# A change to a kernel

A Trainium2 kernel in Tile. Each change is traced through the code before it is run; then its result is given, and at the end why.

## The inputs

From the reference program:

~~~python
kernel_name = 'mk_flamingo_gated_d1_seqx_r4_ea8c8d'
~~~

The reference program's inputs, by name, type and shape:

~~~text
x: float32 [8, 256, 1024]
ctx_4096: float32 [8, 256, 1024]
g_xattn: float32 [1]
g_ffn: float32 [1]
L0_ffn_rmsnorm_weight: float32 [1024]
L0_ffn_Wg: float32 [2752, 1024]
L0_ffn_Wu: float32 [2752, 1024]
L0_ffn_Wd: float32 [1024, 2752]
~~~

## The kernel

This version passes the check below.

~~~python
from contextlib import ExitStack
import numpy as np
import concourse.bass as bass
import concourse.tile as tile
from concourse import mybir
from concourse.masks import make_identity
from concourse._compat import with_exitstack
F32 = mybir.dt.float32
F16 = mybir.dt.float16
BF16 = mybir.dt.bfloat16
AF = mybir.ActivationFunctionType
ALU = mybir.AluOpType
AX = mybir.AxisListType
P = 128
B, L, D, I = 8, 256, 1024, 2752
HC = 512
NU = B * D // HC
NIT = 22
IPAD = NIT * P
NT = B * L // P
MAGIC = 12582912.0
NEG = -3.0e38
QMAX = 127.0
CHUNKS = [(c, min(512, I - c)) for c in range(0, I, 512)]
NCH = len(CHUNKS)
LOW = 10 ** 6
C_FQ, C_FK, C_V, C_W0, C_W1, C_I, C_O = 0, 512, 1024, 1280, 1536, 1792, 2304
C_N = 2304 + 3 * 128
def dft_constants():
    n = 256
    f = np.arange(128)[:, None]
    l = np.arange(n)[None, :]
    ang = 2 * np.pi * ((f * l) % n) / n
    co, si = np.cos(ang), np.sin(ang)
    alt = (-1.0) ** np.arange(n)
    fq = np.concatenate([co, -si])
    fq[0] = alt
    fk = fq.copy()
    fk[128] = 1.0
    fk[128, 255] -= 256.0
    fv = np.concatenate([co[:, :128] + np.outer(co[:, 255], alt[:128]),
                         -si[:, :128] - np.outer(si[:, 255], alt[:128])])
    fv[:, 127] -= fv.sum(1)
    fw0 = np.concatenate([co[:, :128], -si[:, :128]])
    fw1 = fw0.copy()
    fw0[128] = alt[:128]
    w = np.full((128, 1), 2.0 / n)
    w[0] = 1.0 / n
    ir, ii = co * w, -si * w
    ir[0] = alt / n
    o_re, o0_im, o1_im = co[:, :128] * w, -si[:, :128] * w, -si[:, :128] * w
    o0_im[0] = -alt[:128] / n
    two = lambda m: np.concatenate([m.T[:128], m.T[128:]], axis=1)
    t = np.concatenate([two(fq), two(fk), fv.T, fw0.T, fw1.T, ir, ii, o_re, o0_im, o1_im], axis=1)
    assert t.shape == (128, C_N)
    return np.ascontiguousarray(t.astype(np.float32))
@with_exitstack
def gated_block(ctx: ExitStack, tc: tile.TileContext, x, ctxt, g_x, g_f, w_rms, wg, wu, wd, cst, out):
    nc = tc.nc
    PS = bass.MemoryType.PSUM
    keep = ctx.enter_context(tc.tile_pool(name="keep", bufs=1))
    dram = ctx.enter_context(tc.tile_pool(name="dram", bufs=1, space=bass.MemoryType.DRAM))
    x1_d = [dram.tile([L, D], F32, name=f"x1_d{b}") for b in range(B)]
    wuq_d = [dram.tile([n, D], F16, name=f"wuq_d{j}") for j, (_, n) in enumerate(CHUNKS)]
    wdq_d = [dram.tile([P, IPAD], F16, name=f"wdq_d{j}") for j in range(D // P)]
    wsgu_d = dram.tile([2 * NIT, P], F32, name="wsgu_d")
    wsd_d = dram.tile([D // P, P], F32, name="wsd_d")
    wgT = keep.tile([P, 8, I], F16, name="wgT")
    tgx = keep.tile([P, 1], F32, name="tgx")
    tgf = keep.tile([P, 1], F32, name="tgf")
    negmag = keep.tile([P, 1], F32, name="negmag")
    posmag = keep.tile([P, 1], F32, name="posmag")
    nmean2 = keep.tile([P, NT], F32, name="nmean2")
    sq2 = keep.tile([P, NT], F32, name="sq2")
    a2 = keep.tile([P, NT], F32, name="a2")
    ws_gu = keep.tile([P, 2 * NIT], F32, name="ws_gu")
    ws_d = keep.tile([P, D // P], F32, name="ws_d")
    g0 = keep.tile([P, 2], F32, name="g0")
    nc.gpsimd.dma_start(g0[:, 0:1], g_x.partition_broadcast(P))
    nc.gpsimd.dma_start(g0[:, 1:2], g_f.partition_broadcast(P))
    nc.vector.memset(negmag, -MAGIC)
    nc.vector.memset(posmag, MAGIC)
    nc.vector.memset(ws_gu, 1.0)
    nc.scalar.activation(tgx, g0[:, 0:1], AF.Tanh)
    nc.scalar.activation(tgf, g0[:, 1:2], AF.Tanh)
    tc.keep_in_program_order(nc.scalar.preload_act_table_set("natural_log_exp_and_others"))
    def at(p, fn, *a):
        tc.cur_priority = p
        return fn(*a)
    def absmax(dst, t):
        nc.vector.tensor_reduce(dst, t, AX.X, ALU.max, apply_absolute_value=True)
    ph1 = ExitStack()
    pool = lambda n, b, **k: ph1.enter_context(tc.tile_pool(name=n, bufs=b, **k))
    pk = pool("pk", 2)
    pq = pool("pq", 1)
    pp = pool("pp", 2)
    pS = pool("pS", 3)
    pt = pool("pt", 4)
    px = pool("px", 3)
    pY = pool("pY", 2)
    p1 = pool("p1", 1)
    st = pool("st", 3)
    sq = pool("sq", 2)
    sx = pool("sx", 4)
    sm = pool("sm", 3)
    cp = pool("cp", 1)
    psA = pool("psA", 2, space=PS)
    psC = pool("psC", 2, space=PS)
    psW = pool("psW", 2, space=PS)
    psO = pool("psO", 2, space=PS)
    ct = cp.tile([P, C_N], F32, name="ct")
    ident = cp.tile([P, P], F32, name="ident")
    zrow = cp.tile([1, HC], F32, name="zrow")
    last = cp.tile([P, D], BF16, name="last")
    pick = cp.tile([P, B], BF16, name="pick")
    def col(base, k, n=128):
        return ct[:, base + k * n: base + (k + 1) * n]
    def mm(ps, pairs):
        for n, (lhsT, rhs) in enumerate(pairs):
            nc.tensor.matmul(ps, lhsT, rhs, start=(n == 0), stop=(n == len(pairs) - 1))
    def rsqrt_cols(v, n, tag, bufs=2):
        lv = sm.tile([P, n], F32, tag=tag + "l", name=tag + "l", bufs=bufs)
        nc.scalar.activation(lv, v, AF.Ln)
        r = sm.tile([P, n], F32, tag=tag + "r", name=tag + "r", bufs=bufs)
        nc.scalar.activation(r, lv, AF.Exp, scale=-0.5)
        t = sm.tile([P, n], F32, tag=tag + "t", name=tag + "t", bufs=bufs)
        nc.vector.tensor_tensor(t, r, r, ALU.mult)
        nc.vector.tensor_tensor(t, t, v, ALU.mult)
        nc.vector.tensor_scalar(t, t, -0.5, 1.5, ALU.mult, ALU.add)
        nc.vector.tensor_tensor(r, r, t, ALU.mult)
        return r
    def constants():
        nc.sync.dma_start(ct[:, :C_V], cst[:, :C_V])
        nc.sync.dma_start(ct[:, C_V:], cst[:, C_V:])
        make_identity(nc, ident)
        nc.vector.memset(zrow, 0.0)
    def last_rows():
        v = pt.tile([P, 2, HC], F32, tag="t", name="v")
        r = pt.tile([P, 2, HC], F32, tag="t", name="r")
        v, r = (t.rearrange("p a b -> p (a b)") for t in (v, r))
        h = p1.tile([P, D], BF16, tag="junk", name="h")
        nc.gpsimd.memset(v, 0.0)
        nc.gpsimd.memset(last, 0.0)
        for j in range(3):
            nc.sync.dma_start(v[32 * j:32 * j + B], ctxt[:, L - 1, :])
        nc.vector.tensor_tensor(pick, ident[:, 0:B], ident[:, 32:32 + B], ALU.add)
        nc.vector.tensor_tensor(pick, pick, ident[:, 64:64 + B], ALU.add)
        nc.scalar.copy(h, v)
        nc.gpsimd.tensor_copy(last[0:32], h[0:32])
        nc.gpsimd.tensor_tensor(r, v, h, ALU.subtract)
        nc.scalar.copy(last[32:64], r[32:64])
        nc.scalar.copy(h, r)
        nc.gpsimd.tensor_tensor(r, r, h, ALU.subtract)
        nc.scalar.copy(last[64:96], r[64:96])
    def scales(am, rows, n, w):
        nc.vector.tensor_scalar(w, am[:rows, 0:n], 1.0 / QMAX, 1e-8, ALU.mult, ALU.max)
        r = sm.tile([P, 2], F32, tag="wr", name="wr")
        nc.vector.reciprocal(r[:rows, 0:n], w)
        return r
    def quantise(dst, src, r, rows):
        nc.scalar.activation(src, src, AF.Identity, bias=posmag[:rows], scale=r)
        nc.scalar.activation(dst, src, AF.Identity, bias=negmag[:rows])
    def prep_gu(it):
        rows = min(P, I - it * P)
        am = sm.tile([P, 4], F32, tag="wam", name="wam")
        nats = []
        for j, src in enumerate((wg, wu)):
            nat = st.tile([P, D], F32, tag="nat", name="nat")
            nc.sync.dma_start(nat[:rows], src[it * P: it * P + rows, :])
            absmax(am[:rows, j:j + 1], nat[:rows])
            nats.append(nat)
        r = scales(am, rows, 2, ws_gu[:rows, it:it + NIT + 1:NIT])
        for j, nat in enumerate(nats):
            q16 = sq.tile([P, D], F16, tag="q16", name="q16")
            quantise(q16[:rows], nat[:rows], r[:rows, j:j + 1], rows)
            if j:
                nc.sync.dma_start(wuq_d[it // 4][it % 4 * P: it % 4 * P + rows, :], q16[:rows])
            else:
                nc.sync.dma_start_transpose(wgT[:, :, it * P: it * P + rows], q16[:rows])
    def prep_d(dt):
        parts, cols = [], []
        for c0 in range(0, I, D):
            n = min(D, I - c0)
            nat = st.tile([P, D], F32, tag="nat", name="natd")
            nc.sync.dma_start(nat[:, :n], wd[dt * P:(dt + 1) * P, c0:c0 + n])
            parts.append(nat[:, :n])
            cols.append((c0, n))
        am = sm.tile([P, 4], F32, tag="wam", name="wamd")
        for j, t in enumerate(parts):
            absmax(am[:, j + 1:j + 2], t)
        nc.vector.tensor_reduce(am[:, 0:1], am[:, 1:1 + len(parts)], AX.X, ALU.max)
        r = scales(am, P, 1, ws_d[:, dt:dt + 1])[:, 0:1]
        for t, (c0, n) in zip(parts, cols):
            q16 = sq.tile([P, D], F16, tag="q16", name="q16d")
            quantise(q16[:, :n], t, r, P)
            m = n
            if c0 + n == I:
                m = IPAD - c0
                nc.vector.memset(q16[:, n:m], 0.0)
            nc.sync.dma_start(wdq_d[dt][:, c0:c0 + m], q16[:, :m])
    def rows_of(src, n, dst):
        ps = psO.tile([P, HC], F32, tag="o", name="wsp")
        nc.tensor.transpose(ps[:n, :P], src, ident)
        t = sm.tile([P, P], F32, tag="wsT", name="wsT", bufs=1)
        nc.vector.tensor_copy(t[:n], ps[:n, :P])
        nc.sync.dma_start(dst, t[:n])
    def load_batch(b):
        xt = px.tile([P, 2, D], F32, tag="xt", name="xt")
        nc.sync.dma_start(xt, x[b].rearrange("(t p) c -> p t c", p=P))
        mv = sm.tile([P, 2, 2], F32, tag="mv", name="mv")
        junk = p1.tile([P, D], F16, tag="junk", name="junk")
        nm = sm.tile([P, 2], F32, tag="nm", name="nm")
        for t in range(2):
            nc.scalar.activation(junk, xt[:, t], AF.Identity, accum_out=mv[:, 0, t:t + 1])
        nc.vector.tensor_scalar(nm, mv[:, 0], -1.0 / D, None, ALU.mult)
        for t in range(2):
            nc.scalar.activation(junk, xt[:, t], AF.Square, bias=nm[:, t:t + 1], accum_out=mv[:, 1, t:t + 1])
        v = sm.tile([P, 2], F32, tag="var", name="var")
        nc.vector.tensor_scalar(v, mv[:, 1], 1.0 / D, 1e-5, ALU.mult, ALU.add)
        r = rsqrt_cols(v, 2, "ln1")
        s1 = sx.tile([P, 2, 2], F32, tag="s1", name="s1")
        return dict(xt=xt, nm=nm, r=r, s1=s1)
    def load_half(u):
        c0 = u["h"] * HC
        kt = pk.tile([P, 2, HC], F32, tag="kt", name="kt")
        nc.sync.dma_start(kt, ctxt[u["b"], :, c0:c0 + HC].rearrange("(t p) c -> p t c", p=P))
        u.update(kt=kt)
    def twice(ap):
        return ap.unsqueeze(1).to_broadcast([P, 2, HC])
    def prod(u, v, eng=None):
        t = pt.tile([P, 2, HC], F32, tag="t", name="t")
        (eng or nc.vector).tensor_tensor(t, twice(u), v, ALU.mult)
        return t
    def comb(dst, a, b_, op):
        nc.gpsimd.tensor_tensor(dst, a, b_, op)
    def spectra(u):
        c0 = u["h"] * HC
        xt, kt = u["xt"], u["kt"]
        q = pq.tile([P, 2, HC], F32, tag="q", name="q")
        for t in range(2):
            nc.gpsimd.tensor_scalar(q[:, t], xt[:, t, c0:c0 + HC], u["nm"][:, t:t + 1], u["r"][:, t:t + 1], ALU.add, ALU.mult)
        S = pS.tile([P, 3, HC], F32, tag="S", name="S")
        V = pS.tile([P, 2, HC], F32, tag="V", name="V")
        for blk in range(2):
            ps = psA.tile([P, HC], F32, tag="a", name="kf")
            mm(ps, [(col(C_FK, 2 * t + blk), kt[:, t]) for t in range(2)])
            nc.scalar.copy(S[:, blk], ps)
        nc.sync.dma_start(S[1:P, 2], S[1:P, 0])
        nc.sync.dma_start(S[0:1, 2], S[0:1, 1])
        for blk in range(2):
            ps = psA.tile([P, HC], F32, tag="a", name="vf")
            mm(ps, [(col(C_V, blk), kt[:, 1])])
            nc.scalar.copy(V[:, blk], ps)
        ts = []
        for blk in range(2):
            ps = psA.tile([P, HC], F32, tag="a", name="qf")
            mm(ps, [(col(C_FQ, 2 * t + blk), q[:, t]) for t in range(2)])
            ts.append(prod(ps, S[:, 0:2]))
        PP = pp.tile([P, 2, HC], F32, tag="PP", name="PP")
        comb(PP[:, 0], ts[0][:, 0], ts[1][:, 1], ALU.add)
        comb(PP[:, 1], ts[1][:, 0], ts[0][:, 1], ALU.subtract)
        nc.sync.dma_start(S[0:1, 1], zrow)
        u.update(S=S, V=V, PP=PP)
    def select(u):
        W = pp.tile([P, 4, 256], F32, tag="W", name="W")
        for c in range(0, 4, 2):
            select_pair(u["PP"], c, W[:, c:c + 2])
        u.update(W=W)
    def select_pair(PP, c, W):
        ps = psC.tile([P, 2, 256], F32, tag="c", name="corr")
        mxs = sm.tile([P, 2, 24], F32, tag="mxs", name="mxs")
        nc.gpsimd.memset(mxs, NEG)
        for j in range(2):
            mm(ps[:, j], [(PP[:, k, (c + j) * P:(c + j + 1) * P], ct[:, C_I + 256 * k:C_I + 256 * k + 256]) for k in range(2)])
        for j in range(2):
            r1 = pp.tile([P, 256], F32, tag="r1", name="r1")
            nc.vector.max(mxs[:, j, 0:8], ps[:, j])
            nc.vector.match_replace(r1, mxs[:, j, 0:8], ps[:, j], NEG)
            nc.vector.max(mxs[:, j, 13:21], r1)
            nc.vector.match_replace(W[:, j], mxs[:, j, 8:16], r1, NEG)
        e = sm.tile([P, 2, 16], F32, tag="e", name="e")
        nc.vector.tensor_tensor(e, mxs[:, :, 0:16], mxs[:, :, 0:1].to_broadcast([P, 2, 16]), ALU.subtract)
        nc.scalar.activation(e, e, AF.Exp)
        s = sm.tile([P, 2], F32, tag="s", name="s")
        nc.vector.tensor_reduce(s, e, AX.X, ALU.add)
        nc.scalar.activation(s, s, AF.Ln)
        nb = sm.tile([P, 2], F32, tag="nb", name="nb")
        nc.vector.scalar_tensor_tensor(nb, s, -1.0, mxs[:, :, 0], ALU.mult, ALU.subtract)
        E = pp.tile([P, 2, 256], F32, tag="E", name="E")
        for j in range(2):
            nc.scalar.activation(E[:, j], ps[:, j], AF.Exp, bias=nb[:, j:j + 1])
        nc.vector.scalar_tensor_tensor(W, W, -1.0e38, E, ALU.is_le, ALU.mult)
    def transpose_w(u):
        WT = p1.tile([P, 2, HC], F32, tag="WT", name="WT")
        for j in range(2):
            ps = psO.tile([P, HC], F32, tag="o", name="wt")
            for c in range(4):
                nc.tensor.transpose(ps[:, c * P:(c + 1) * P], u["W"][:, c, j * P:(j + 1) * P], ident)
            nc.scalar.copy(WT[:, j], ps)
        u.update(WT=WT)
    def aggregate(u):
        WT, S, V = u["WT"], u["S"], u["V"]
        Y0 = pY.tile([P, 2, HC], F32, tag="Y0", name="Y0")
        Y1 = pY.tile([P, 2, HC], F32, tag="Y1", name="Y1")
        def wf(base, j, blk):
            ps = psW.tile([P, HC], F32, tag="w", name="wf")
            mm(ps, [(col(base, blk), WT[:, j])])
            return ps
        w0r = wf(C_W0, 0, 0)
        a = prod(w0r, V)
        c = prod(w0r, S[:, 1:3])
        w0i = wf(C_W0, 0, 1)
        b_ = prod(w0i, V)
        comb(Y1[:, 0], a[:, 0], b_[:, 1], ALU.add)
        comb(Y1[:, 1], a[:, 1], b_[:, 0], ALU.subtract)
        d = prod(w0i, S[:, 0:2])
        comb(Y0[:, 0], c[:, 1], d[:, 1], ALU.add)
        comb(Y0[:, 1], c[:, 0], d[:, 0], ALU.subtract)
        w1s = p1.tile([P, HC], F32, tag="w1s", name="w1s")
        nc.scalar.copy(w1s, wf(C_W1, 1, 0))
        e = prod(w1s, V, nc.gpsimd)
        comb(Y0, Y0, e, ALU.add)
        f = prod(wf(C_W1, 1, 1), V)
        comb(Y0[:, 0], Y0[:, 0], f[:, 1], ALU.add)
        comb(Y0[:, 1], Y0[:, 1], f[:, 0], ALU.subtract)
        u.update(Y=(Y0, Y1))
    def inverse(u):
        c0 = u["h"] * HC
        for t in (1, 0):
            Y = u["Y"][t]
            ps = psO.tile([P, HC], F32, tag="o", name="o")
            mm(ps, [(pick[:, u["b"]:u["b"] + 1].to_broadcast([P, P]), last[:, c0:c0 + HC]),
                    (col(C_O, 0), Y[:, 0]), (col(C_O, 1 + t), Y[:, 1])])
            xs = u["xt"][:, t, c0:c0 + HC]
            nc.vector.scalar_tensor_tensor(xs, ps, tgx, xs, ALU.mult, ALU.add, accum_out=u["s1"][:, t, u["h"]:u["h"] + 1])
        if u["h"]:
            finish(u["b"], u["xt"], u["s1"])
            if u["b"] in (5, 7):
                norm2(0 if u["b"] == 5 else 6, u["b"] + 1)
    def finish(b, xt, s1):
        nc.sync.dma_start(x1_d[b].rearrange("(t p) c -> p t c", p=P), xt)
        nm = nmean2[:, 2 * b:2 * b + 2]
        nc.vector.tensor_tensor(nm, s1[:, :, 0], s1[:, :, 1], ALU.add)
        nc.vector.tensor_scalar(nm, nm, -1.0 / D, None, ALU.mult)
        junk = p1.tile([P, D], F16, tag="junk", name="junk")
        for t in range(2):
            nc.scalar.activation(junk, xt[:, t], AF.Square, bias=nm[:, t:t + 1], accum_out=sq2[:, 2 * b + t:2 * b + t + 1])
    def norm2(b0, b1):
        n = 2 * (b1 - b0)
        ss = sq2[:, 2 * b0:2 * b1]
        v = sm.tile([P, n], F32, tag=f"v2{n}", name="v2", bufs=1)
        nc.vector.tensor_scalar(v, ss, 1.0 / D, 1e-5, ALU.mult, ALU.add)
        r = rsqrt_cols(v, n, f"ln2{n}", 1)
        u = sm.tile([P, n], F32, tag=f"u2{n}", name="u2", bufs=1)
        nc.vector.tensor_tensor(u, r, r, ALU.mult)
        nc.vector.tensor_tensor(u, u, ss, ALU.mult)
        nc.vector.tensor_scalar(u, u, 1.0 / D, 1e-6, ALU.mult, ALU.add)
        r2 = rsqrt_cols(u, n, f"ln3{n}", 1)
        nc.vector.tensor_tensor(a2[:, 2 * b0:2 * b1], r, r2, ALU.mult)
    units = []
    def load(n):
        if n < NU:
            b, h = divmod(n, 2)
            u = dict(b=b, h=h)
            u.update(load_batch(b) if h == 0 else {k: units[-1][k] for k in ("xt", "nm", "r", "s1")})
            load_half(u)
            units.append(u)
    def pri(n, stage):
        return 10000 + 10000 * n + 2000 * stage
    load(0)
    constants()
    load(1)
    last_rows()
    for it in range(NIT):
        at(LOW + 1000 * it, prep_gu, it)
    for dt in range(D // P):
        at(LOW + 100000 + 1000 * dt, prep_d, dt)
    for n in range(NU + 3):
        for k, stage, fn in ((2, 2, transpose_w), (3, 3, inverse), (2, 2, aggregate), (1, 1, select), (0, 0, spectra)):
            if 0 <= n - k < NU:
                at(pri(n - k, stage), fn, units[n - k])
        at(pri(n + 2, 0) - 1000, load, n + 2)
    tc.cur_priority = 2 * LOW
    rows_of(ws_gu, 2 * NIT, wsgu_d)
    rows_of(ws_d, D // P, wsd_d)
    ph1.close()
    pool = lambda n, b, **k: ctx.enter_context(tc.tile_pool(name=n, bufs=b, reuse_waits="tile", **k))
    f0 = pool("f0", 1)
    f3 = pool("f3", 3)
    f1 = pool("f1", 1)
    hp = pool("hp", 8)
    f2 = pool("f2", 2)
    fs = pool("fs", 3)
    wp = pool("wp", 1)
    psG = pool("psG", 3, space=PS)
    psU = pool("psU", 3, space=PS)
    psD = pool("psD", 2, space=PS)
    wr_b = f0.tile([P, D], F32, name="wr_b")
    xqT2 = [f0.tile([P, 8, P], F16, name=f"xqT{j}") for j in range(2)]
    wsg_b = f0.tile([P, I], F32, name="wsg_b")
    wsu_b = f0.tile([P, I], F32, name="wsu_b")
    wuT = [f1.tile([P, 8, n], F16, name=f"wuT{j}") for j, (_, n) in enumerate(CHUNKS)]
    wsd_b = wp.tile([P, D], F32, name="wsd_b")
    wdT = [wp.tile([P, NIT, 512], F16, name=f"wdT{j}") for j in range(2)]
    def ffn_load(tt):
        y = f0.tile([P, D], F32, tag="y", name="y")
        nc.sync.dma_start(y, x1_d[tt // 2][tt % 2 * P:(tt % 2 + 1) * P, :])
        return y
    def ffn_in(tt, y):
        nc.vector.scalar_tensor_tensor(y, y, nmean2[:, tt:tt + 1], wr_b, ALU.add, ALU.mult)
        am = fs.tile([P, 4], F32, tag="am", name="am")
        absmax(am[:, 0:1], y)
        nc.vector.tensor_tensor(am[:, 1:2], am[:, 0:1], a2[:, tt:tt + 1], ALU.mult)
        s = fs.tile([P, 1], F32, tag="s", name="s")
        nc.vector.tensor_scalar(s, am[:, 1:2], 1.0 / QMAX, 1e-8, ALU.mult, ALU.max)
        nc.vector.reciprocal(am[:, 2:3], s)
        nc.vector.tensor_tensor(am[:, 3:4], am[:, 2:3], a2[:, tt:tt + 1], ALU.mult)
        nc.scalar.activation(y, y, AF.Identity, bias=posmag, scale=am[:, 3:4])
        xq = f0.tile([P, D], F16, tag="xq", name="xq")
        nc.scalar.activation(xq, y, AF.Identity, bias=negmag)
        xqT = xqT2[tt % 2]
        nc.sync.dma_start_transpose(xqT, xq)
        return s, xqT
    def ffn_mid(tt, s, xqT, before, between):
        am = fs.tile([P, 8], F32, tag="hm", name="hm")
        hs = []
        for j, (c0, n) in enumerate(CHUNKS):
            pg = psG.tile([P, 512], F32, tag="g", name="pg")
            for k in range(8):
                nc.tensor.matmul(pg[:, :n], xqT[:, k], wgT[:, k, c0:c0 + n], start=(k == 0), stop=(k == 7))
            pu = psU.tile([P, 512], F32, tag="u", name="pu")
            for k in range(8):
                nc.tensor.matmul(pu[:, :n], xqT[:, k], wuT[j][:, k], start=(k == 0), stop=(k == 7))
            g = f3.tile([P, 512], F32, tag="g", name="g")
            nc.vector.tensor_tensor(g[:, :n], pg[:, :n], wsg_b[:, c0:c0 + n], ALU.mult)
            nc.scalar.activation(g[:, :n], g[:, :n], AF.Silu, scale=s)
            nc.gpsimd.tensor_tensor(g[:, :n], g[:, :n], wsu_b[:, c0:c0 + n], ALU.mult)
            h = hp.tile([P, 512], F32, tag="h", name="h")
            nc.vector.tensor_tensor(h[:, :n], pu[:, :n], g[:, :n], ALU.mult)
            absmax(am[:, j:j + 1], h[:, :n])
            hs.append(h)
            if before is not None:
                quant_h(before, 2 * j)
            if j in between:
                between[j]()
        sc = fs.tile([P, 4], F32, tag="sc", name="sc")
        nc.vector.tensor_reduce(sc[:, 0:1], am[:, 0:NCH], AX.X, ALU.max)
        nc.vector.tensor_tensor(sc[:, 0:1], sc[:, 0:1], s, ALU.mult)
        nc.vector.tensor_scalar(sc[:, 1:2], sc[:, 0:1], 1.0 / QMAX, 1e-8, ALU.mult, ALU.max)
        nc.vector.reciprocal(sc[:, 2:3], sc[:, 1:2])
        nc.vector.tensor_tensor(sc[:, 2:3], sc[:, 2:3], s, ALU.mult)
        nc.vector.tensor_tensor(sc[:, 3:4], sc[:, 1:2], tgf, ALU.mult)
        return dict(tt=tt, sc=sc, hs=hs)
    def quant_h(w, j0):
        for j in range(j0, min(j0 + 2, NCH)):
            if j == 0:
                w["q2"] = f1.tile([P, IPAD], F16, tag="q", name="q2")
                nc.gpsimd.memset(w["q2"][:, I:], 0.0)
            h, (c0, n) = w["hs"][j], CHUNKS[j]
            nc.scalar.activation(h[:, :n], h[:, :n], AF.Identity, bias=posmag, scale=w["sc"][:, 2:3])
            nc.vector.tensor_scalar(w["q2"][:, c0:c0 + n], h[:, :n], -MAGIC, None, ALU.add)
            if j == NCH - 1:
                w["q2T"] = f1.tile([P, NIT, P], F16, tag="q2T", name="q2T")
                nc.sync.dma_start_transpose(w["q2T"], w["q2"])
    def ffn_out(w):
        tt, sc, q2T = w["tt"], w["sc"], w["q2T"]
        for j in range(2):
            d0 = 512 * j
            xo = f2.tile([P, 512], F32, tag="xo", name="xo")
            nc.sync.dma_start(xo, x1_d[tt // 2][tt % 2 * P:(tt % 2 + 1) * P, d0:d0 + 512])
            ps = psD.tile([P, 512], F32, tag="d", name="pd")
            for k in range(NIT):
                m = min(P, I - k * P)
                nc.tensor.matmul(ps, q2T[:m, k], wdT[j][:m, k], start=(k == 0), stop=(k == NIT - 1))
            o = f3.tile([P, 512], F32, tag="g", name="o")
            nc.vector.scalar_tensor_tensor(o, ps, sc[:, 3:4], wsd_b[:, d0:d0 + 512], ALU.mult, ALU.mult)
            nc.gpsimd.tensor_tensor(xo, xo, o, ALU.add)
            nc.sync.dma_start(out[tt * P:(tt + 1) * P, d0:d0 + 512], xo)
    nc.sync.dma_start(wr_b, w_rms.partition_broadcast(P))
    nxt = [ffn_in(0, ffn_load(0))]
    flat = wsgu_d.rearrange("a b -> (a b)")
    nc.sync.dma_start(wsg_b, flat[0:I].partition_broadcast(P))
    nc.sync.dma_start(wsu_b, flat[IPAD:IPAD + I].partition_broadcast(P))
    for t, src in zip(wuT, wuq_d):
        nc.sync.dma_start_transpose(t, src)
    nc.sync.dma_start(wsd_b, wsd_d.rearrange("a b -> (a b)").partition_broadcast(P))
    for dt in range(D // P):
        nc.sync.dma_start_transpose(wdT[dt // 4][:, :, dt % 4 * P:(dt % 4 + 1) * P], wdq_d[dt])
    prev = None
    for tt in range(NT):
        cur = nxt.pop()
        between = {}
        if tt + 1 < NT:
            between = {1: lambda: nxt.append(ffn_load(tt + 1)), 3: lambda: nxt.append(ffn_in(tt + 1, nxt.pop()))}
        mid = ffn_mid(tt, *cur, prev, between)
        if prev is not None:
            ffn_out(prev)
        prev = mid
    for j in range(0, NCH, 2):
        quant_h(prev, j)
    ffn_out(prev)
_INS = ["x", "ctx_4096", "g_xattn", "g_ffn", "L0_ffn_rmsnorm_weight", "L0_ffn_Wg", "L0_ffn_Wu", "L0_ffn_Wd"]
def kernel(**inputs):
    import concourse.bacc as _bacc
    from concourse.bass_utils import run_bass_kernel_spmd as _run
    nc = _bacc.Bacc("TRN2", target_bir_lowering=False, num_devices=1)
    arrays, args = {}, []
    for name in _INS:
        a = np.ascontiguousarray(inputs[name])
        arrays[f"in_{name}_dram"] = a
        args.append(nc.dram_tensor(f"in_{name}_dram", a.shape, mybir.dt.from_np(a.dtype), kind="ExternalInput").ap())
    cst = dft_constants()
    arrays["dft_dram"] = cst
    args.append(nc.dram_tensor("dft_dram", cst.shape, F32, kind="ExternalInput").ap())
    o = nc.dram_tensor("out_0_dram", (B, L, D), F32, kind="ExternalOutput").ap()
    args.append(o.rearrange("b l d -> (b l) d"))
    with tile.TileContext(nc, schedule_with_timeline_sim=True) as tc:
        gated_block(tc, *args)
    r = _run(nc, [arrays], core_ids=[0])
    return r.results[0]["out_0_dram"]
~~~

## The check

Each version is built for the chip and then run in the instruction-level simulator with its race detector on. The run must end, and the outputs must be finite and agree with the reference within bounds. A version can fail by a data race, a semaphore race, a deadlock, NaN or inf, wrong values, a read of memory that it has not written, or a refusal by the build. The simulator fills memory that was never written with NaN and refuses most reads of bytes that still belong to an earlier tile. Tile gives a tile its slot at its first write; tiles of one tag take their slots in the order in which the code first writes them, while other ready work may be reordered; a deadlock over slots is found when the kernel is built.

## Change 1, to the kernel above

~~~diff
--- before.py
+++ after.py
@@ -24,23 +24,25 @@
 CHUNKS = [(c, min(512, I - c)) for c in range(0, I, 512)]
 NCH = len(CHUNKS)
 LOW = 10 ** 6
-C_FQ, C_FK, C_V, C_W0, C_W1, C_I, C_O = 0, 512, 1024, 1280, 1536, 1792, 2304
-C_N = 2304 + 3 * 128
+C_FQ, C_FK, C_V, C_W0, C_W1, C_I, C_O = 0, 256, 512, 768, 1024, 1280, 1792
+C_N = 1792 + 4 * 128
 def dft_constants():
     n = 256
     f = np.arange(128)[:, None]
     l = np.arange(n)[None, :]
     ang = 2 * np.pi * ((f * l) % n) / n
+    mid = np.pi * ((f * (2 * l + 1)) % (2 * n)) / n
     co, si = np.cos(ang), np.sin(ang)
+    cm, sm = np.cos(mid), np.sin(mid)
     alt = (-1.0) ** np.arange(n)
-    fq = np.concatenate([co, -si])
-    fq[0] = alt
-    fk = fq.copy()
-    fk[128] = 1.0
-    fk[128, 255] -= 256.0
-    fv = np.concatenate([co[:, :128] + np.outer(co[:, 255], alt[:128]),
-                         -si[:, :128] - np.outer(si[:, 255], alt[:128])])
+    fk = np.concatenate([cm[:, :128], -sm[:, :128]])
+    fk[128] = -alt[:128]
+    fq = fk.copy()
+    fq[0] = 0.0
+    fv = np.concatenate([cm[:, :128] + np.outer(cm[:, 255], alt[:128]),
+                         -sm[:, :128] - np.outer(sm[:, 255], alt[:128])])
     fv[:, 127] -= fv.sum(1)
+    fv = fv[:, ::-1]
     fw0 = np.concatenate([co[:, :128], -si[:, :128]])
     fw1 = fw0.copy()
     fw0[128] = alt[:128]
@@ -48,10 +50,11 @@
     w[0] = 1.0 / n
     ir, ii = co * w, -si * w
     ir[0] = alt / n
-    o_re, o0_im, o1_im = co[:, :128] * w, -si[:, :128] * w, -si[:, :128] * w
-    o0_im[0] = -alt[:128] / n
-    two = lambda m: np.concatenate([m.T[:128], m.T[128:]], axis=1)
-    t = np.concatenate([two(fq), two(fk), fv.T, fw0.T, fw1.T, ir, ii, o_re, o0_im, o1_im], axis=1)
+    o0_re, o0_im = cm[:, :128] * w, -sm[:, :128] * w
+    o1_re, o1_im = o0_re[:, ::-1], o0_im[:, ::-1].copy()
+    o0_im[0] = alt[:128] / n
+    o1_im[0] = 0.0
+    t = np.concatenate([fq.T, fk.T, fv.T, fw0.T, fw1.T, ir, ii, o0_re, o0_im, o1_re, o1_im], axis=1)
     assert t.shape == (128, C_N)
     return np.ascontiguousarray(t.astype(np.float32))
 @with_exitstack
@@ -95,7 +98,7 @@
     pq = pool("pq", 1)
     pp = pool("pp", 2)
     pS = pool("pS", 3)
-    pt = pool("pt", 4)
+    pt = pool("pt", 3)
     px = pool("px", 3)
     pY = pool("pY", 2)
     p1 = pool("p1", 1)
@@ -110,9 +113,9 @@
     psO = pool("psO", 2, space=PS)
     ct = cp.tile([P, C_N], F32, name="ct")
     ident = cp.tile([P, P], F32, name="ident")
-    zrow = cp.tile([1, HC], F32, name="zrow")
     last = cp.tile([P, D], BF16, name="last")
     pick = cp.tile([P, B], BF16, name="pick")
+    dc = cp.tile([P, B, P], BF16, name="dc")
     def col(base, k, n=128):
         return ct[:, base + k * n: base + (k + 1) * n]
     def mm(ps, pairs):
@@ -133,7 +136,7 @@
         nc.sync.dma_start(ct[:, :C_V], cst[:, :C_V])
         nc.sync.dma_start(ct[:, C_V:], cst[:, C_V:])
         make_identity(nc, ident)
-        nc.vector.memset(zrow, 0.0)
+        nc.gpsimd.memset(dc, 0.0)
     def last_rows():
         v = pt.tile([P, 2, HC], F32, tag="t", name="v")
         r = pt.tile([P, 2, HC], F32, tag="t", name="r")
@@ -145,6 +148,7 @@
             nc.sync.dma_start(v[32 * j:32 * j + B], ctxt[:, L - 1, :])
         nc.vector.tensor_tensor(pick, ident[:, 0:B], ident[:, 32:32 + B], ALU.add)
         nc.vector.tensor_tensor(pick, pick, ident[:, 64:64 + B], ALU.add)
+        nc.vector.tensor_scalar(dc[:, :, 0], pick, -256.0, None, ALU.mult)
         nc.scalar.copy(h, v)
         nc.gpsimd.tensor_copy(last[0:32], h[0:32])
         nc.gpsimd.tensor_tensor(r, v, h, ALU.subtract)
@@ -204,9 +208,15 @@
         t = sm.tile([P, P], F32, tag="wsT", name="wsT", bufs=1)
         nc.vector.tensor_copy(t[:n], ps[:n, :P])
         nc.sync.dma_start(dst, t[:n])
+    def load_halves(t, rows):
+        nc.sync.dma_start(t[:, 0], rows[:P])
+        nc.sync.dma_start(t[:, 1], rows[P:][::-1])
+    def fold(t):
+        nc.gpsimd.tensor_tensor(t[:, 2], t[:, 0], t[:, 1], ALU.add)
+        nc.gpsimd.tensor_tensor(t[:, 0], t[:, 0], t[:, 1], ALU.subtract)
     def load_batch(b):
         xt = px.tile([P, 2, D], F32, tag="xt", name="xt")
-        nc.sync.dma_start(xt, x[b].rearrange("(t p) c -> p t c", p=P))
+        load_halves(xt, x[b])
         mv = sm.tile([P, 2, 2], F32, tag="mv", name="mv")
         junk = p1.tile([P, D], F16, tag="junk", name="junk")
         nm = sm.tile([P, 2], F32, tag="nm", name="nm")
@@ -218,12 +228,13 @@
         v = sm.tile([P, 2], F32, tag="var", name="var")
         nc.vector.tensor_scalar(v, mv[:, 1], 1.0 / D, 1e-5, ALU.mult, ALU.add)
         r = rsqrt_cols(v, 2, "ln1")
+        nc.vector.tensor_tensor(nm, nm, r, ALU.mult)
         s1 = sx.tile([P, 2, 2], F32, tag="s1", name="s1")
         return dict(xt=xt, nm=nm, r=r, s1=s1)
     def load_half(u):
         c0 = u["h"] * HC
-        kt = pk.tile([P, 2, HC], F32, tag="kt", name="kt")
-        nc.sync.dma_start(kt, ctxt[u["b"], :, c0:c0 + HC].rearrange("(t p) c -> p t c", p=P))
+        kt = pk.tile([P, 3, HC], F32, tag="kt", name="kt")
+        load_halves(kt[:, 0:2], ctxt[u["b"], :, c0:c0 + HC])
         u.update(kt=kt)
     def twice(ap):
         return ap.unsqueeze(1).to_broadcast([P, 2, HC])
@@ -236,30 +247,33 @@
     def spectra(u):
         c0 = u["h"] * HC
         xt, kt = u["xt"], u["kt"]
-        q = pq.tile([P, 2, HC], F32, tag="q", name="q")
+        q = pq.tile([P, 3, HC], F32, tag="q", name="q")
         for t in range(2):
-            nc.gpsimd.tensor_scalar(q[:, t], xt[:, t, c0:c0 + HC], u["nm"][:, t:t + 1], u["r"][:, t:t + 1], ALU.add, ALU.mult)
+            nc.scalar.activation(q[:, t], xt[:, t, c0:c0 + HC], AF.Identity, bias=u["nm"][:, t:t + 1], scale=u["r"][:, t:t + 1])
         S = pS.tile([P, 3, HC], F32, tag="S", name="S")
         V = pS.tile([P, 2, HC], F32, tag="V", name="V")
-        for blk in range(2):
-            ps = psA.tile([P, HC], F32, tag="a", name="kf")
-            mm(ps, [(col(C_FK, 2 * t + blk), kt[:, t]) for t in range(2)])
-            nc.scalar.copy(S[:, blk], ps)
-        nc.sync.dma_start(S[1:P, 2], S[1:P, 0])
-        nc.sync.dma_start(S[0:1, 2], S[0:1, 1])
         for blk in range(2):
             ps = psA.tile([P, HC], F32, tag="a", name="vf")
             mm(ps, [(col(C_V, blk), kt[:, 1])])
             nc.scalar.copy(V[:, blk], ps)
+        fold(kt)
+        for blk in range(2):
+            ps = psA.tile([P, HC], F32, tag="a", name="kf")
+            more = [] if blk else [(dc[:, u["b"]], last[:, c0:c0 + HC])]
+            mm(ps, more + [(col(C_FK, blk), kt[:, 2 - 2 * blk])])
+            nc.scalar.copy(S[:, blk], ps)
+        nc.sync.dma_start(S[:, 2], S[:, 0])
+        fold(q)
         ts = []
         for blk in range(2):
             ps = psA.tile([P, HC], F32, tag="a", name="qf")
-            mm(ps, [(col(C_FQ, 2 * t + blk), q[:, t]) for t in range(2)])
+            mm(ps, [(col(C_FQ, blk), q[:, 2 - 2 * blk])])
             ts.append(prod(ps, S[:, 0:2]))
         PP = pp.tile([P, 2, HC], F32, tag="PP", name="PP")
         comb(PP[:, 0], ts[0][:, 0], ts[1][:, 1], ALU.add)
         comb(PP[:, 1], ts[1][:, 0], ts[0][:, 1], ALU.subtract)
-        nc.sync.dma_start(S[0:1, 1], zrow)
+        nc.sync.dma_start(S[0:1, 0], S[0:1, 1])
+        nc.sync.dma_start(S[0:1, 1], dc[P - 1:P].rearrange("p a b -> p (a b)").bitcast(F32))
         u.update(S=S, V=V, PP=PP)
     def select(u):
         W = pp.tile([P, 4, 256], F32, tag="W", name="W")
@@ -330,7 +344,7 @@
             Y = u["Y"][t]
             ps = psO.tile([P, HC], F32, tag="o", name="o")
             mm(ps, [(pick[:, u["b"]:u["b"] + 1].to_broadcast([P, P]), last[:, c0:c0 + HC]),
-                    (col(C_O, 0), Y[:, 0]), (col(C_O, 1 + t), Y[:, 1])])
+                    (col(C_O, 2 * t), Y[:, 0]), (col(C_O, 2 * t + 1), Y[:, 1])])
             xs = u["xt"][:, t, c0:c0 + HC]
             nc.vector.scalar_tensor_tensor(xs, ps, tgx, xs, ALU.mult, ALU.add, accum_out=u["s1"][:, t, u["h"]:u["h"] + 1])
         if u["h"]:
@@ -475,7 +489,8 @@
             o = f3.tile([P, 512], F32, tag="g", name="o")
             nc.vector.scalar_tensor_tensor(o, ps, sc[:, 3:4], wsd_b[:, d0:d0 + 512], ALU.mult, ALU.mult)
             nc.gpsimd.tensor_tensor(xo, xo, o, ALU.add)
-            nc.sync.dma_start(out[tt * P:(tt + 1) * P, d0:d0 + 512], xo)
+            rows = out[tt * P:(tt + 1) * P, d0:d0 + 512]
+            nc.sync.dma_start(rows[::-1] if tt % 2 else rows, xo)
     nc.sync.dma_start(wr_b, w_rms.partition_broadcast(P))
     nxt = [ffn_in(0, ffn_load(0))]
     flat = wsgu_d.rearrange("a b -> (a b)")
~~~

### Trace

1. Hunks in order.
 - Constants: offsets become 0, 256, 512, 768, 1024, 1280, 1792; `C_N` = 2304. Half-sample tables `cm`, `sm` feed `fk`, `fq`, `fv` and four output blocks.
 - `pt` goes from 4 to 3 slots of tag "t". `zrow` goes; `dc` [P, 8, 128] BF16 comes, with a memset and a column write.
 - `load_halves` and `fold` are new. `xt[:, 1]` and `kt[:, 1]` hold reversed rows; `kt` and `q` grow to three planes.
 - `nm` is multiplied by `r`; q moves to ScalarE.
 - `spectra` is reordered: vf, fold, kf with an extra bf16 matmul, one copy of S plane 0, fold q, qf, and two row patches.
 - `inverse` indexes `C_O` by `2 * t`. Odd output tiles are stored through `rows[::-1]`.

2. Table widths: fq.T, fk.T, fv.T, fw0.T and fw1.T are 256 each, 1280 in all. `ir` and `ii` are 256 each, reaching 1792; four blocks of 128 reach 2304. The offsets and the assert agree. The names `cm, sm` are local to `dft_constants`, so the pool `sm` is untouched.

3. Is folding valid? The angle at row l is 2πf(l+½)/256. At 255−l it is 2πf minus that, so cosine repeats and sine changes sign. Plane 1 holds row 255−p on partition p. The real block takes `kt[:, 2]` (sum) for blk 0, and the imaginary block takes `kt[:, 0]` (difference) for blk 1: `2 - 2 * blk` gives 2, 0. The Nyquist row `-alt[:128]` is antisymmetric and sits in blk 1, which uses the difference. `fold` writes plane 2 before overwriting plane 0, and never plane 1.

4. Row 0 of the correlation: q has real 0 and imaginary −N_q, k has real DC and imaginary −N_k. `PP[:, 0]` row 0 is 0·DC + N_q·N_k, matched by `ir[0] = alt / n`. `PP[:, 1]` row 0 meets `ii[0]`, which is zero. The dropped DC term only shifts all lags equally, to which maximum selection and softmax are insensitive. The half-sample phase cancels in Q·conj(K).

5. Row 0 of the aggregate: it needs plane 2 = DC, plane 1 = 0, plane 0 = Nyquist. `nc.sync.dma_start(S[:, 2], S[:, 0])` copies DC; after the products, `S[0:1, 0]` takes `S[0:1, 1]` = −N_k, then plane 1 is cleared. `Y0[:, 1]` row 0 is −W_nyq·(−N_k) = +W_nyq·N_k, and `o0_im[0] = alt[:128] / n` carries the plus sign. The old sign pair was minus and minus, so the flip is needed and present. `o1_im` was copied before that assignment and its row 0 is zero.

6. V: `kt[:, 1]` partition p is value index 127−p, and `fv = fv[:, ::-1]` comes after the column-127 adjustment. The extra element at angle 255 zeroes Nyquist as before; `fv[128]` is −sin 0 = 0. For t=1 `o1_re` and `o1_im` are column-reversed, matching the reversed residual in `xt[:, 1]`.

7. Does DC subtract the last row correctly? `dc[p, b, 0]` = −256·pick. Column 0 of `dc[:, b]` has −256 at p = b, 32+b, 64+b, exact in bf16; `last` holds the three bf16 terms there and zeros elsewhere. Output row 0 gains −256·k[255], other rows gain 0. The bf16 matmul has start, the fp32 one stops; both cover the same [128, 512] bank, so the accumulation flags follow the Trainium skill's PSUM page: the first clears, the next adds.

8. Is the zero source really zero? `dc[P - 1:P]` is partition 127. `pick[127]` is 0, since identity columns 0–7, 32–39, 64–71 have no one there. But 0 × −256 is −0.0, bf16 0x8000. Viewed as fp32, eight words become 0x00008000, about 4.6e-41, the rest zero. They sit at columns 64·b of `S[0, 1]` and contribute nothing visible to Y0. The shape is 1024 bf16 = 512 fp32, matching `S[0:1, 1]`. Finite and harmless.

9. Writers before readers: `nc.gpsimd.memset(dc, 0.0)` in `constants` fills all of it, `last_rows` writes column 0 after, and both precede any `spectra`. `kt[:, 2]` and `q[:, 2]` come from `fold` before their matmuls. `nm` is rescaled after the Square passes read it, and its only other reader is `spectra`: r·x + nm·r equals (x + nm)·r.

10. Three "t" slots: first-write order is v, r, then per trip a, c, b_, d, e, f, ts0, ts1. First trips: v and r take two, ts0 the third; ts1 waits until v or r ends, which needs only `last_rows`. Aggregate: a, c, b_ fill all three. d waits for the Y1 combs, which read only a and b_ and need no new "t". They precede d in the code, so d gets a slot. Then c, d end with the Y0 combs, and e, f follow. ts0 and ts1 need two after that. Last trips have only aggregates. No tile waits for a later one, so no cycle.

11. Space: the change is kt +4096, q +2048, dc +2048, zrow −2048, pt −4096, ct −1536, net +512 B. Phase one in bytes, with small tiles rounded to 32: keep 44608, pk 12288, pq 6144, pp 22528, pS 30720, pt 12288, px 24576, pY 16384, p1 8192, st 12288, sq 4096, sx 128, sm 3104, cp 13856. The total is 211200 against about 212,800 (the Trainium skill's SBUF page gives about 208 KiB usable). It fits with about 1,600 B.

12. DMA hazards: the S plane-2 copy reads `S[:, 0]`, the later DMA writes `S[0:1, 0]`, and the next writes `S[0:1, 1]`, which the former reads. The Trainium skill's DMA page says a shared queue does not order them; Tile's access tracking on S adds the waits, since all are overlapping accesses of one tile.

13. Operand legality: `fold` runs on GpSimd with SBUF only. The activation reads [P, 1] bias and scale from SBUF. `dc[:, :, 0]` is a strided bf16 write to SBUF. The reversed row slices are negative steps on the DRAM side only, with contiguous last dims; the Trainium skill does not say whether a DMA may step negatively, and the slicing code is unseen. This stays the open risk. The `bitcast` view is likewise contiguous.

14. Output: x1_d keeps odd tiles reversed; `nmean2`, `a2`, y and xo share that order, and `rows[::-1] if tt % 2` restores it for tt = 1, 3, …, 15, while even tiles stay straight.

15. Weighing: algebra, slots, space and row patches close. The riskiest new access is the reversed DRAM slice, whose consistent pairing is closed by `rows[::-1] if tt % 2 else rows`; a build refusal there is the main residual. The forecast is a pass.

Verdict before the run: it passes the check (chance of passing: 80 in 100).

### Result

The version was refused by the build.

~~~text
ValueError: I-161: neuron-cc cannot compile the DMA traced at kernel.py:213. Its source access pattern on in_x_dram is [[-1024, 128], [1, 1024]] ([step, count] in elements, after Bass reshaped it to match the other side), starting at element 261120. Dim 0 has a step of -1024, and only a later dim may step backwards through DRAM. Issue one DMA for each step of dim 0, or copy in forward order and reorder afterwards (a matmul with a flipped identity reverses the partitions of finite values).
  line 534, in kernel: r = _run(nc, [arrays], core_ids=[0])
~~~

## Trying a fix

Step 13 left this open: the slice `rows[P:][::-1]` gives in_x_dram step -1024 in dim 0 from element 261120. The `ctxt` loads and the odd output store repeat the slip. The row reversal has to sit in a later DRAM dim.

~~~diff
--- before.py
+++ after.py
@@ -65,4 +65,7 @@
     dram = ctx.enter_context(tc.tile_pool(name="dram", bufs=1, space=bass.MemoryType.DRAM))
     x1_d = [dram.tile([L, D], F32, name=f"x1_d{b}") for b in range(B)]
+    xr_d = [dram.tile([P, D], F32, name=f"xr_d{b}") for b in range(B)]
+    cr_d = [dram.tile([P, D], F32, name=f"cr_d{b}") for b in range(B)]
+    or_d = [dram.tile([P, D], F32, name=f"or_d{b}") for b in range(B)]
     wuq_d = [dram.tile([n, D], F16, name=f"wuq_d{j}") for j, (_, n) in enumerate(CHUNKS)]
     wdq_d = [dram.tile([P, IPAD], F16, name=f"wdq_d{j}") for j in range(D // P)]
@@ -209,7 +212,10 @@
         nc.vector.tensor_copy(t[:n], ps[:n, :P])
         nc.sync.dma_start(dst, t[:n])
-    def load_halves(t, rows):
+    def strips(ap):
+        return ap.rearrange("p (a c) -> a p c", a=8)
+    def load_halves(t, rows, rev):
         nc.sync.dma_start(t[:, 0], rows[:P])
-        nc.sync.dma_start(t[:, 1], rows[P:][::-1])
+        nc.sync.dma_start(strips(rev), strips(rows[P:])[:, ::-1])
+        nc.sync.dma_start(t[:, 1], rev)
     def fold(t):
         nc.gpsimd.tensor_tensor(t[:, 2], t[:, 0], t[:, 1], ALU.add)
@@ -217,5 +223,5 @@
     def load_batch(b):
         xt = px.tile([P, 2, D], F32, tag="xt", name="xt")
-        load_halves(xt, x[b])
+        load_halves(xt, x[b], xr_d[b])
         mv = sm.tile([P, 2, 2], F32, tag="mv", name="mv")
         junk = p1.tile([P, D], F16, tag="junk", name="junk")
@@ -235,5 +241,5 @@
         c0 = u["h"] * HC
         kt = pk.tile([P, 3, HC], F32, tag="kt", name="kt")
-        load_halves(kt[:, 0:2], ctxt[u["b"], :, c0:c0 + HC])
+        load_halves(kt[:, 0:2], ctxt[u["b"], :, c0:c0 + HC], cr_d[u["b"]][:, c0:c0 + HC])
         u.update(kt=kt)
     def twice(ap):
@@ -491,5 +497,10 @@
             nc.gpsimd.tensor_tensor(xo, xo, o, ALU.add)
             rows = out[tt * P:(tt + 1) * P, d0:d0 + 512]
-            nc.sync.dma_start(rows[::-1] if tt % 2 else rows, xo)
+            if tt % 2:
+                rev = or_d[tt // 2][:, d0:d0 + 512]
+                nc.sync.dma_start(rev, xo)
+                nc.sync.dma_start(strips(rows)[:, ::-1], strips(rev))
+            else:
+                nc.sync.dma_start(rows, xo)
     nc.sync.dma_start(wr_b, w_rms.partition_broadcast(P))
     nxt = [ffn_in(0, ffn_load(0))]
~~~

Each reversed transfer now runs from DRAM to DRAM with eight column strips as dim 0, stepping forward, and the rows backwards in dim 1; the SBUF transfers are all forward. Every staging slice is written once, before its reader, and Tile orders the pair. SBUF space is unchanged. The residual risks are a reshaping that moves the negative step back to dim 0, a refused slice, or a numerical fault that the build refusal hid. Chance of passing: 77 in 100.

The patched version passed the check.

The pass confirms that the patch cures the refusal: strips as dim 0 with the rows backwards in dim 1 are accepted, for x and `ctxt` as source and for `out` as destination. Values and races also passed in the simulator; the version was not run on a chip. The fold and the half-sample tables stay. The price is a second DMA for each reversed transfer, and 24 DRAM staging tiles, three for each batch. The row reversal did not have to sit in a later DRAM dim, as the text before the patch puts it: the message also offers one DMA for each step of dim 0, or a forward copy that is reordered afterwards. No hunk was tested alone.

## Why change 1 failed

The rule comes from the build's message: a DRAM access pattern may step backwards only in a dim after the first. A reversed row slice that faces the partitions of an SBUF tile has the rows as dim 0, so it breaks the rule however contiguous its last dim is. Before the change, the loads of x and `ctxt` used `(t p) c -> p t c` and `out` was stored in row order, so every step was forward.

On a chip. The build refuses this version, so no program exists and nothing reaches a chip.

The trace in hindsight. Step 13 reached the right place and let it go. It noted that the reversed row slices are "negative steps on the DRAM side only, with contiguous last dims", called this the open risk, and step 15 still forecast a pass at 80. The contiguous last dim was treated as reassuring, but the message's rule concerns dim 0.

The passing kernel prints no backward DRAM slice, so the form was new three times over: x, `ctxt` and `out`. That warranted more than a residual doubt. Step 15 then tested only whether load and store pair up, which answers for values, not for legality.

The space sum of step 11 recounts to 211200 bytes. The algebra of steps 3 to 7 and the slot order of step 10 are consistent with the patched version, which keeps those lines.

To carry over. When a change adds a reversed slice to a DMA, write out the DRAM side's [step, count] list: by the build's message a negative step in dim 0 is refused, even with a contiguous last dim, while a later dim may step backwards. The list that counts is the one after the reshaping that matches the other side. Matching reversals on load and store show correct values, not that the DMA can be compiled.
